# A change to a kernel

A Trainium2 kernel in raw Bass. Each change is traced through the code before it is run; then its result is given, and at the end why.

## The inputs

From the reference program:

~~~python
kernel_name = 'mk_recurrent_d1_jaxref_r4_da2846'
_drawn_inputs = setup_inputs
def setup_inputs(seed: int=0):
    np.random.seed(seed)
    _w = jnp.asarray
    def _L0_attn_setup():
        import jax, jax.numpy as jnp
        import numpy as np
        D_IN = 512
        D_OUT = 512
        NUM_HEADS = 16
        HEAD_DIM = D_OUT // NUM_HEADS
        BLOCK_SIZE = 512
        BATCH = 4
        key = jax.random.key(seed)
        k_x, k_q, k_k, k_v, k_o = jax.random.split(key, 5)
        scale = 1.0 / np.sqrt(D_IN)
        return {'x': jax.random.normal(k_x, (BATCH, BLOCK_SIZE, D_IN), dtype=jnp.float32), 'Wq': jax.random.normal(k_q, (D_OUT, D_IN), dtype=jnp.float32) * scale, 'Wk': jax.random.normal(k_k, (D_OUT, D_IN), dtype=jnp.float32) * scale, 'Wv': jax.random.normal(k_v, (D_OUT, D_IN), dtype=jnp.float32) * scale, 'Wo': jax.random.normal(k_o, (D_OUT, D_OUT), dtype=jnp.float32) * scale}
    _L0_attn_in = _L0_attn_setup()
    def _L0_ffn_setup():
        import jax, jax.numpy as jnp
        import numpy as np
        B, S, D, H = (4, 512, 512, 2048)
        def fwht(x):
            orig_shape = x.shape
            n = orig_shape[-1]
            x = x.reshape(-1, n)
            h = 1
            while h < n:
                xb = x.reshape(-1, n // (2 * h), 2, h)
                a = xb[:, :, 0, :]
                b = xb[:, :, 1, :]
                x = jnp.stack([a + b, a - b], axis=2).reshape(-1, n)
                h *= 2
            scale = jnp.asarray(1.0 / np.sqrt(n), dtype=x.dtype)
            return (x * scale).reshape(orig_shape)
        key = jax.random.key(seed)
        kx, k1, k2, k3 = jax.random.split(key, 4)
        x = jax.random.normal(kx, (B, S, D), dtype=jnp.float32)
        W1 = jax.random.normal(k1, (H, D), dtype=jnp.float32) * (1.0 / np.sqrt(D))
        W2 = jax.random.normal(k2, (D, H), dtype=jnp.float32) * (1.0 / np.sqrt(H))
        W3 = jax.random.normal(k3, (H, D), dtype=jnp.float32) * (1.0 / np.sqrt(D))
        return {'x': x, 'W1': W1, 'W2': W2, 'W3': W3}
    _L0_ffn_in = _L0_ffn_setup()
    _d = {'L0_attn_x': _L0_attn_in['x'], 'L0_attn_Wq': _L0_attn_in['Wq'], 'L0_attn_Wk': _L0_attn_in['Wk'], 'L0_attn_Wv': _L0_attn_in['Wv'], 'L0_attn_Wo': _L0_attn_in['Wo'], 'L0_ffn_W1': _L0_ffn_in['W1'], 'L0_ffn_W2': _L0_ffn_in['W2'], 'L0_ffn_W3': _L0_ffn_in['W3']}
    _x0 = _d['L0_attn_x']
    _d['L0_attn_x'] = jax.random.normal(jax.random.fold_in(jax.random.key(seed), 1), (2, 1024, 512), dtype=_x0.dtype)
    del _x0
    return _d
def setup_inputs(seed=0):
    import zlib
    import numpy as np
    out = dict(_drawn_inputs(seed))
    spreads = {}
    factors = {}
    for name, (base, spread) in spreads.items():
        noise = np.random.default_rng([zlib.crc32(name.encode()), seed]).standard_normal(out[name].shape)
        drawn = base * np.exp(spread * noise) if base else spread * noise
        out[name] = jnp.asarray(drawn.astype(out[name].dtype))
    for name, factor in factors.items():
        out[name] = (out[name] * factor).astype(out[name].dtype)
    return out
~~~

## The kernel

This version passes the check below. Parts that the changes do not touch are left out, as marked.

~~~python
import concourse.bass as bass
from concourse import mybir
from contextlib import ExitStack
F32 = mybir.dt.float32
F32R = mybir.dt.float32r
F16 = mybir.dt.float16
BF16 = mybir.dt.bfloat16
ALU = mybir.AluOpType
ACT = mybir.ActivationFunctionType
AX = mybir.AxisListType
P = 128
B, S, D = 2, 1024, 512
HID = 2048
NH, DH = 16, 32
KT = D // P
JT = HID // P
NT = S // P
W = 512
NC = S // W
TPC = W // P
# ... lines 21 to 23 left out
MASKED = -1e38
VC = 66
# ... lines 26 to 31 stand in the diff
NE, NP = 4, 8
SLOTS = NH * NS
# ... lines 34 to 39 left out
LOWEST = -3e38
COPY_AT = [7, 3]
# ... lines 42 to 48 stand in the diff
GMM = 3 * KT
FFN_ALL = NH * GROUPS * GMM
def ffn_upto(g):
    even, last = SLOTS - NS, SLOTS + 2
    if g < even:
        return FFN_PRE + (g + 1) * GROUPS * GMM // NS
    done = FFN_PRE + even * GROUPS * GMM // NS
    return min(FFN_ALL, done + (FFN_ALL - done) * (g + 1 - even) // (last + 1 - even))
# ... lines 57 to 63 stand in the diff
    with ctx:
        def sb(name, shape, dt, stack=ctx):
            return stack.enter_context(nc.sbuf_tensor(name, shape, dt))
# ... lines 67 to 70 left out
        ident = sb("ident", [P, P], F32)
        had_r = sb("had_r", [P, P], F32R)
        v_scale = sb("v_scale", [P, D], F32)
        v_unscale = sb("v_unscale", [P, KT], F32)
# ... lines 75 to 80 stand in the diff
        stats = sb("stats", [P, NT, 6], F32)
        mv = sb("mv", [P, NT, 2], F32)
# ... lines 83 to 90 left out
        with ExitStack() as r:
            qk_st = [sb(f"qk_st{i}", [P, 2, S], F32R, r) for i in (1, 2)]
        wo_hi = sb("wo_hi", [P, KT, D], F32R)
        wo_lo = sb("wo_lo", [P, KT, D], F32R)
# ... lines 95 to 112 stand in the diff
            p_hi = [sb(f"p_hi{i}", [P, W], F16, r) for i in range(NP)]
            p_lo = [sb(f"p_lo{i}", [P, W], F16, r) for i in range(NP)]
            gate_t = sb("gate_t", [P, W], F32, r)
            o_sb = [sb(f"o_sb{i}", [P, TPC, VN], F32, r) for i in range(NC)]
            rden = [sb(f"rden{i}", [P, TPC], F32, r) for i in range(NC)]
            qk_st.insert(0, sb("qk_st0", [P, 2, S], F32R, r))
# ... lines 119 to 129 stand in the diff
        SB = [bank("s0"), bank("s1")]
        M = bank("m", 2)
        X = bank("xs")
        O = bank("o")
# ... lines 134 to 138 left out
        split_hi, split_lo = sem("split_hi"), sem("split_lo")
# ... lines 140 to 143 left out
        proj_ps, proj_hi_done, proj_lo_done = (sem(n) for n in ("proj_ps", "proj_hi_done", "proj_lo_done"))
# ... lines 145 to 148 left out
        qk_stored = [sem(f"qk_stored{i}") for i in range(NB)]
        wht_loaded, wht_step, wht_stored = sem("wht_loaded"), sem("wht_step"), sem("wht_stored")
        ones_ready = sem("ones_ready")
# ... lines 152 to 154 left out
        scores_ps, exp_done, mask_done, p_hi_done, p_lo_done, pv_done = (
            sem(n) for n in ("scores_ps", "exp_done", "mask_done", "p_hi_done", "p_lo_done", "pv_done"))
        max_begun, mask_begun = sem("max_begun"), sem("mask_begun")
        o_copied, rden_done, sum_done, ctx_done = (
            sem(n) for n in ("o_copied", "rden_done", "sum_done", "ctx_done"))
        w13_in, w13_hi_done, w13_lo_done = sem("w13_in"), sem("w13_hi_done"), sem("w13_lo_done")
        ffn_ps, tanh_done, gate_done, hidden_done = (
# ... lines 162 to 169 stand in the diff
        h_hi_done = [sem(f"h_hi_done{i}") for i in range(2)]
# ... lines 171 to 178 left out
        NQ = 2 * KT
        def stage_no(b, i):
            return b * (NQ + JT) + i
        def split_no(b, i):
            return b * NQ + i
# ... lines 184 to 192 left out
        def end_phase(e, n):
            e.drain().then_inc(phase_done, 1)
            e.wait_ge(phase_done, ENGINES * n)
        QK_GROUPS = ([(c, m, o) for c in range(NC - 1) for m in range(2) for o in range(KT)]
                     + [(NC - 1, m, o) for o in range(KT) for m in range(2)])
        NQK = len(QK_GROUPS)
        NG = NQK + NT
# ... lines 200 to 206 stand in the diff
        def max_bank(t):
            return M[:].rearrange("p b w -> p (b w)") if t >= TPC else X[:, 0, :]
        def diagonal(s):
            c, k = STEPS[s]
            return k - c * TPC if k >= c * TPC else None
        def stacks_loaded(n):
# ... lines 213 to 221 stand in the diff
        def max_slots(j):
# ... lines 223 to 235 left out
        def _(sp):
            begin_at_one(sp, *y_stored)
            def load_weight(b, i):
                if i >= 3:
                    sp.wait_ge(split_lo, split_no(b, i) - 2)
# ... lines 241 to 254 left out
            def load_slab(s):
# ... lines 256 to 259 left out
            def store_slab(s):
# ... lines 261 to 267 stand in the diff
                    if i == KT + 1:
                        sp.dma_start(wv_raw[:], wv.rearrange("(k p) d -> p k d", p=P)).then_inc(wv_in, 16)
                if b == 0:
# ... lines 271 to 278 stand in the diff
                        step(slab)
                    if g == KT:
# ... lines 281 to 291 stand in the diff
                if b > 0:
# ... lines 293 to 298 left out
            def store_maxima(n):
                sp.wait_ge(m_lo_done, n + 1)
                for row, part in ((STACK, m_hi), (STACK + 1, m_lo)):
                    sp.dma_start(q_st[n % NH % 3][row:row + 1, :].rearrange("o (t p) -> o t p", p=P).bitcast(F32),
                                 part[:].bitcast(F32)).then_inc(m_in, 16)
            def heads(b):
                n0 = b * NH
                for j in range(NH):
                    n = n0 + j
                    if j + 2 < NH:
# ... lines 309 to 318 stand in the diff
                for half in range(2):
# ... lines 320 to 322 left out
                sp.wait_ge(p_lo_done, (n0 + NH) * NS)
                if b == 0:
                    sp.wait_ge(wht_stored, D // P * 16)
# ... lines 326 to 330 left out
            def tail(b):
                if b == 0:
                    for a in range(3, JT + 5):
# ... lines 334 to 336 left out
                        if a >= 5:
                            sp.wait_ge(g_lo_done, a - 4)
                            for part, src in ((0, g_hi), (1, g_lo)):
                                sp.dma_start(g_dram[part, :, a - 5, :].bitcast(F32),
# ... lines 341 to 346 stand in the diff
                    sp.dma_start(x_in[i][:], x[b, bass.ds(t * P, P), :]).then_inc(x_again[i], 16)
# ... lines 348 to 353 stand in the diff
                    sp.wait_ge(attn_ps, (b + 1) * NT)
# ... lines 355 to 365 left out
            load_slab(0)
# ... lines 367 to 377 stand in the diff
            pool.memset(causal[:], 0.0).then_inc(const_ready, 1)
            pool.wait_ge(const_ready, 2)
            pool.affine_select(out=ident[:], in_=ident[:], compare_op=ALU.not_equal, fill=1.0, base=0,
# ... lines 381 to 384 left out
            def slab_step(s, st, half, part):
                if s == D // P - 1:
                    src, dst = (wht_in[1], wht_in[0]) if st % 2 == 0 else (wht_in[0], wht_in[1])
                else:
                    src, dst = (wht_in[s % 2], wht_mid) if st % 2 == 0 else (wht_mid, wht_in[s % 2])
                h = 1 << st
                sv = src[:].rearrange("p (g two h) d -> p g two (h d)", two=2, h=h)
                dv = dst[:].rearrange("p (g two h) d -> p g two (h d)", two=2, h=h)
                n = JT // 2 // h
                if st == 0:
                    pool.wait_ge(wht_loaded, (s + 1) * 16)
                    if s == D // P - 1:
                        pool.wait_ge(wht_stored, s * 16)
                if s > 0 or st > 0:
                    pool.wait_ge(wht_step, s * 16 + st * 4)
                if n > 1:
                    at = (slice(None), slice(part * n // 2, (part + 1) * n // 2))
                    o, a, c = dv[at][:, :, half, :], sv[at][:, :, 0, :], sv[at][:, :, 1, :]
                else:
# ... lines 404 to 411 stand in the diff
            def mask(q):
                pool.wait_ge(exp_done, q + 1)
# ... lines 414 to 422 left out
            def combine(n, c):
                pool.wait_ge(o_copied, n * NC + c + 1)
                pool.tensor_tensor(o_sb[c][:, :, 0:DH], o_sb[c][:, :, 0:DH], o_sb[c][:, :, DH:2 * DH], ALU.add
                                   ).then_inc(sum_done, 1)
                pool.wait_ge(rden_done, n * NC + c + 1)
                pool.wait_ge(sum_done, n * NC + c + 1)
                j = n % NH
                pool.tensor_tensor(ctx_nat[:, c * TPC:(c + 1) * TPC, j * DH:(j + 1) * DH], o_sb[c][:, :, 0:DH],
                                   rden[c][:].unsqueeze(2).broadcast_to([P, TPC, DH]), ALU.mult
                                   ).then_inc(ctx_done, 1)
            def heads(b):
                for j in range(NH):
# ... lines 435 to 439 left out
                    if j + 1 < NH:
# ... lines 441 to 446 stand in the diff
                        mask(n * NS + s)
                        if b == 0 and 2 <= j < 10 and s >= NS - 2:
                            slab_step(D // P - 1, j // 2 - 1, j % 2, s - NS + 2)
                combine(b * NH + NH - 1, 1)
            for b in range(B):
                pool.memset(vparts[:, :, :, 2 * DH:VN], 1.0).then_inc(ones_ready, 1)
                if b == 0:
                    pool.memset(ones_r[:].bitcast(F32), 1.0).then_inc(ones_ready, 1)
                    pool.wait_ge(xn_done, NT)
                    transform_slab(0)
                    transform_slab(1)
# ... lines 458 to 468 stand in the diff
                k = stage_no(b, i)
                act.wait_ge(stage_in[k % 3], stage_count(k))
                act.activation(w_hi[i // KT][:, i % KT, :], stage[k % 3][:], ACT.Copy).then_inc(split_hi, 1)
            def split_wv(b, kt):
                act.wait_ge(wv_scaled, b * KT + kt + 1)
                act.activation(w_hi[2][:, kt, :], wv_raw[:, kt, :], ACT.Copy).then_inc(wv_hi_done, 1)
# ... lines 475 to 478 left out
            def project(b):
                def xt(t):
                    act.wait_ge(xt_ps, b * NT + t + 1)
                    act.activation(xt_hi[:, :, t * P:(t + 1) * P],
                                   SB[t % 2][:, 0, :].rearrange("p (k c) -> p k c", k=KT), ACT.Copy
                                   ).then_inc(xt_hi_done, 1)
# ... lines 485 to 491 stand in the diff
                    root(b, 0)
                for t in range(TPC):
# ... lines 494 to 508 left out
                if b == 0:
                    act.wait_ge(had_in, 16)
                    act.activation(had_r[:], had[:], ACT.Copy).then_inc(had_ready, 1)
                for t in range(NT):
                    g = NQK + t
                    act.wait_ge(proj_ps, b * NG + g + 1)
                    act.activation(vparts[:, t, :, 0:DH], group_bank(g).rearrange("p (h d) -> p h d", h=NH),
                                   ACT.Copy).then_inc(proj_hi_done, 1)
                    if t == MT_BEFORE - 1:
                        maxima_hi(b * NH)
            def exp(q):
# ... lines 520 to 523 left out
                act.activation(expd[q % NE][:, 0:end - need], SB[q % 2][:, 0, need - start:end - start],
                               ACT.Exp).then_inc(exp_done, 1)
            def probs_hi(q):
                n, s = divmod(q, NS)
                _, need, end = score_cols(*STEPS[s])
                act.wait_ge(exp_done, q + 1)
# ... lines 530 to 534 left out
            def copy_o(n, c):
                act.wait_ge(pv_done, n * NS + (NS if c else TPC))
# ... lines 537 to 539 left out
            def tanh(n, c):
                act.wait_ge(ffn_ps, n * GROUPS + 2 * c + 1)
                after(act, hidden_done, n * NC + c)
                act.activation(gate_t[:], F[0][:, 0, :], ACT.Tanh, scale=0.5).then_inc(tanh_done, 1)
            def w13_high(n):
                act.wait_ge(w13_in, (n + 1) * 16)
                after(act, ffn_ps, (n - 1) * GROUPS)
                act.activation(w13_hi[n % 2][:], w13[:], ACT.Copy).then_inc(w13_hi_done, 1)
            def wo_high(b, kt):
                if kt == 0:
                    act.wait_ge(scores_ps, (b * NH + NH - 2) * NS)
# ... lines 551 to 553 left out
            def maxima_hi(n):
                act.wait_ge(mt_ps, n + 1)
                after(act, m_in, n * 32)
                act.activation(m_hi[:], X[0:NT, 0, 0:P], ACT.Copy, scale=-1.0).then_inc(m_hi_done, 1)
# ... lines 558 to 563 stand in the diff
                        copy_o(n0 + j, 0)
                    if s == COPY_AT[1] and j > 0:
                        copy_o(n0 + j - 1, 1)
# ... lines 567 to 573 left out
                    if s == W13_AT and j + 1 < NH:
                        w13_high(n0 + j + 1)
                    if g in WO_PLAN:
# ... lines 577 to 582 stand in the diff
                        act.wait_ge(h_used[i], 1 + t + b * NT)
                        act.activation(h_hi[i][:], hidden[:, i * (JT // 2):(i + 1) * (JT // 2), bass.ds(t * P, P)],
                                       ACT.Copy).then_inc(h_hi_done[i], 1)
                def w2_high(a):
                    k = stage_no(0, NQ) + a
                    act.wait_ge(stage_in[k % 3], stage_count(k))
                    if a >= 2:
# ... lines 590 to 604 stand in the diff
                            for a in (2 * t, 2 * t + 1):
                                act.wait_ge(had_ps, a + 1)
                                act.activation(g_hi[:, a, :], F[a % 2][:, 0, :], ACT.Copy, scale=W2_SCALE
                                               ).then_inc(g_hi_done, 1)
                                if a + 2 < JT:
                                    w2_high(a + 2)
                    if t >= 1:
                        act.wait_ge(attn_ps, b * NT + t)
                        act.activation(ctx_nat[:, t - 1, :], M[:, (t - 1) % 2, :], ACT.Copy
                                       ).then_inc(attn_done, 1)
                def gate(tp, i):
                    act.wait_ge(h_used[1], 1 + tp * 2 + (i + 1 + b * NT))
                    act.wait_ge(y_stored[i], 1 + (tp + b * NT // 2) * 16)
                    act.activation(y[i][:], F[i][:, 0, :], ACT.Tanh, scale=0.5).then_inc(silu_t, 1)
# ... lines 619 to 626 left out
                gate(NT // 2 - 1, 0)
# ... lines 628 to 638 stand in the diff
            def split_weight(b, i):
                k = stage_no(b, i)
                dve.wait_ge(split_hi, split_no(b, i) + 1)
                hi, lo = w_hi[i // KT], w_lo[i // KT]
                dve.tensor_tensor(lo[:, i % KT, :], stage[k % 3][:], hi[:, i % KT, :].bitcast(F32),
                                  ALU.subtract).then_inc(split_lo, 1)
# ... lines 645 to 700 left out
            def project(b):
# ... lines 702 to 706 left out
                def qk(g):
                    dve.wait_ge(proj_hi_done, b * NG + g + 1)
                    ps, hi = group_bank(g), qk_hi[g % NB][:].bitcast(F32)
                    dve.scalar_tensor_tensor(qk_lo[g % NB][:], ps, SCALE if QK_GROUPS[g][1] == 0 else 1.0, hi,
                                             ALU.mult, ALU.subtract).then_inc(proj_lo_done, 1)
# ... lines 712 to 725 left out
                for g in range(TPC, NQK):
# ... lines 727 to 740 left out
                            scale_wv(b, kt)
# ... lines 742 to 749 stand in the diff
                        maxima(b * NH, r)
                    g = NQK + t
# ... lines 752 to 757 stand in the diff
                t = MAX_ORDER[r]
# ... lines 759 to 764 left out
            def maxima_lo(n):
                dve.wait_ge(m_hi_done, n + 1)
                dve.scalar_tensor_tensor(m_lo[:], X[0:NT, 0, 0:P], -1.0, m_hi[:].bitcast(F32), ALU.mult,
                                         ALU.subtract).then_inc(m_lo_done, 1)
            def probs_lo(q):
                _, need, end = score_cols(*STEPS[q % NS])
                dve.wait_ge(p_hi_done, q + 1)
                dve.tensor_tensor(p_lo[q % NP][:, 0:end - need], expd[q % NE][:, 0:end - need],
                                  p_hi[q % NP][:, 0:end - need], ALU.subtract).then_inc(p_lo_done, 1)
            def wo_low(b, kt):
                if kt == 0:
                    dve.wait_ge(scores_ps, (b * NH + NH - 1) * NS)
# ... lines 777 to 780 left out
            def denominators(n, c):
                dve.wait_ge(o_copied, n * NC + c + 1)
                dve.reciprocal(rden[c][:], o_sb[c][:, :, 2 * DH]).then_inc(rden_done, 1)
            def gate(n, c):
                dve.wait_ge(tanh_done, n * NC + c + 1)
                dve.scalar_tensor_tensor(gate_t[:], gate_t[:], 1.0, F[0][:, 0, :], ALU.add, ALU.mult
                                         ).then_inc(gate_done, 1)
            def hide(n, c):
                dve.wait_ge(gate_done, n * NC + c + 1)
                dve.wait_ge(ffn_ps, n * GROUPS + 2 * c + 2)
                if n == 3 * KT and c == 0:
                    dve.wait_ge(wht_stored, D // P * 16)
                dve.tensor_tensor(hidden[:, n % NH:n % NH + 1, c * W:(c + 1) * W], gate_t[:].unsqueeze(1),
                                  F[1][:], ALU.mult).then_inc(hidden_done, 1)
            def heads(b):
                n0 = b * NH
                for g in range(SLOTS + DRAIN):
# ... lines 798 to 806 left out
                    for jf, c, m in GROUP_PLAN.get(g - 1, []):
                        if m == 0:
                            gate(n0 + jf, c)
                        else:
                            hide(n0 + jf, c)
                    if g - 1 in WO_PLAN:
# ... lines 813 to 818 stand in the diff
                        dve.wait_ge(h_hi_done[i], t + (b * NT + 1))
                        dve.tensor_tensor(h_lo[i][:],
                                          hidden[:, i * (JT // 2):(i + 1) * (JT // 2), bass.ds(t * P, P)],
                                          h_hi[i][:].bitcast(F32), ALU.subtract).then_inc(h_lo_done[i], 1)
                def w2_low(a):
# ... lines 824 to 826 left out
                        dve.wait_ge(had_ps, a - 1)
# ... lines 828 to 839 stand in the diff
                        for a in (2 * t, 2 * t + 1):
# ... lines 841 to 859 left out
                dve.wait_ge(attn_done, (b + 1) * NT)
# ... lines 861 to 872 left out
                finish(NT // 2 - 1, 1)
# ... lines 874 to 884 stand in the diff
            def three(o, a_hi, a_lo, b_hi, b_lo, first, last):
# ... lines 886 to 888 left out
            def transpose_xn(b, t):
# ... lines 890 to 892 left out
                for kt in range(KT):
                    mm = pe.transpose(SB[t % 2][:, 0, kt * P:(kt + 1) * P], xb[:, t, kt * P:(kt + 1) * P],
                                      ident[:])
                mm.then_inc(xt_ps, 1)
            def project(b):
                def group(g):
                    if g >= 4:
                        pe.wait_ge(proj_lo_done, b * NG + g - 3)
                    o = group_bank(g)
                    if g < NQK:
                        c, m, r = QK_GROUPS[g]
                        pe.wait_ge(xt_lo_done, b * NT + (c + 1) * TPC)
                        pe.wait_ge(split_lo, split_no(b, (m + 1) * KT))
# ... lines 906 to 908 left out
                    for kt in range(KT):
# ... lines 910 to 915 left out
                        mm = three(o, *a, *v, kt == 0, kt == KT - 1)
# ... lines 917 to 943 left out
            def transpose_v_scale():
                pe.wait_ge(v_scale_step, 3)
                for kt in range(KT):
                    mm = pe.transpose(M[:, 1, kt * P:(kt + 1) * P], v_scale[:, kt * P:(kt + 1) * P], ident[:])
                mm.then_inc(unscale_ps, 1)
            def maxima(n, r):
# ... lines 950 to 957 left out
                for at in range(0, end, W):
                    width = min(W, max(end - at, 2 * P))
                    mm = pe.matmul(max_bank(t)[:, at:at + width], q[0:STACK, t * P:(t + 1) * P],
                                   k[0:STACK, at:at + width], start=True, stop=True)
                mm.then_inc(max_ps, 1)
            def transpose_maxima(n):
                pe.wait_ge(max_done, (n + 1) * NT)
                pe.transpose(X[0:NT, 0, 0:P], mx[n % 2][:], ident[:]).then_inc(mt_ps, 1)
            def scores(q):
# ... lines 967 to 972 left out
                pe.matmul(SB[q % 2][:, 0, 0:end - start], k_st[n % NH % 3][0:STACK + 2, k * P:(k + 1) * P],
                          q_st[n % NH % 3][0:STACK + 2, start:end], start=True, stop=True).then_inc(scores_ps, 1)
            def context(q):
# ... lines 976 to 981 stand in the diff
                v = vparts[:, k, n % NH, 0:VN]
                for t in range(need // P, end // P):
# ... lines 984 to 987 left out
                    mm = pe.matmul(o, p_lo[q % NP][:, at:at + P], v, start=False, stop=t == k,
                                   skip_group_check=True)
                mm.then_inc(pv_done, 1)
            def ffn(n, first, end):
                for i in range(first, end):
# ... lines 993 to 1001 left out
                    mm = pe.matmul(F[m][:, 0, :], w, v, start=k == 0, stop=k == GMM - 1)
                    if k == GMM - 1:
                        mm.then_inc(ffn_ps, 1)
# ... lines 1005 to 1010 stand in the diff
                    at = ffn_upto(g - 1)
# ... lines 1012 to 1018 left out
                    if g % 4 == 2 and 4 <= g < SLOTS + 4:
                        for q in range(g - 6, g - 2):
# ... lines 1021 to 1037 stand in the diff
                    pe.matmul(F[a % 2][:, 0, :], had_r[:], w2_hi[a % 2], start=True, stop=False)
                    pe.matmul(F[a % 2][:, 0, :], had_r[:], w2_lo[a % 2], start=False, stop=True
                              ).then_inc(had_ps, 1)
                def attention_out(t):
                    if t == 0:
                        pe.wait_ge(wo_lo_done, (b + 1) * KT)
                    pe.wait_ge(ct_lo_done, b * NT + t + 1)
                    if t >= 2:
                        pe.wait_ge(attn_done, b * NT + t - 1)
                    for kt in range(KT):
# ... lines 1048 to 1061 stand in the diff
                    for h in range(2):
                        pe.wait_ge(h_lo_done[h], t + (b * NT + 1))
                        for k in range(JT // 2):
                            j = h * (JT // 2) + k
                            mm = three(F[i][:, 0, :], h_hi[h][:, k, :], h_lo[h][:, k, :], g_hi[:, j, :],
                                       g_lo[:, j, :], j == 0, j == JT - 1)
                        mm.then_inc(h_used[h], 1)
                if b == 0:
                    pe.wait_ge(g_lo_done, JT)
# ... lines 1071 to 1076 left out
                    for t in range(2):
                        transpose_xn(b + 1, t)
# ... lines 1079 to 1089 stand in the diff
    from concourse.bass_utils import run_bass_kernel_spmd
    def tiles(w):
# ... lines 1092 to 1113 left out
~~~

## The check

Each version is built for the chip and then run in the instruction-level simulator with its race detector on. The run must end, and the outputs must be finite and agree with the reference within bounds. A version can fail by a data race, a semaphore race, a deadlock, NaN or inf, wrong values, a read of memory that it has not written, or a refusal by the build. The simulator fills memory that was never written with NaN and refuses most reads of bytes that still belong to an earlier tile. The race detector takes semaphore waits and drains, with what follows from them, as order. Queue order serves between TensorE's matmuls and transposes, except in the row-tile case below; on another engine it does not order a compute instruction's write after an earlier compute instruction's read, whatever the distance. It also counts as data races, when nothing orders them, two engines on one PSUM bank and 32-partition quadrant, reads included; two matmuls from different row tiles of one tiling mode into one bank and quadrant; and two Pool instructions in which different Q7 cores both read or both write the same 16 partitions, the cores being counted from each operand's start partition. A wait on an engine's compute instruction covers its earlier compute instructions. Most reads of SBUF or PSUM bytes last written under another tensor's name are refused, padding included.

## Change 1, to the kernel above

~~~diff
--- before.py
+++ after.py
@@ -26,6 +26,7 @@
 VN = 2 * DH + 1
 STACK = 3 * DH
 STACK_LOADS = 3 * 16
+QK_STORES = 2 * 16
 STEPS = [(c, k) for c in range(NC) for k in range(TPC * (c + 1))]
 NS = len(STEPS)
 MAX_ORDER = [7, 0, 6, 1, 5, 2, 4, 3]
@@ -42,7 +43,7 @@
 W13_AT = 2
 WO_AT = [0, 1, 12, 13]
 WV_AT = {9: (0, 1), 10: (2, 3)}
-MAX_BEFORE = {0: [0], 1: [1, 2], 2: [3, 4], 3: [5], 4: [6], 5: [7]}
+MAX_BEFORE = {1: [0], 2: [1, 2], 3: [3, 4], 4: [5, 6], 5: [7]}
 MT_BEFORE = 7
 NB = 4
 GROUPS = 4
@@ -57,7 +58,7 @@
 def ffn_slot(i):
     return next(g for g in range(-1, SLOTS + DRAIN) if ffn_upto(g) > i)
 def build(nc, x, wq, wk, wv, wo, w1w3, w2, hadamard, out):
-    stacks = nc.dram_tensor("qk_stacks", [2, 3, D, S], F32R, kind="Internal").ap()
+    qk_parts = nc.dram_tensor("qk_parts", [4, D, S], F32R, kind="Internal").ap()
     w2b_dram = nc.dram_tensor("w2_butterflied", [JT, P, D], F32, kind="Internal").ap()
     g_dram = nc.dram_tensor("w2_transformed", [2, P, JT, D], F32R, kind="Internal").ap()
     ctx = ExitStack()
@@ -75,6 +76,7 @@
         causal = sb("causal", [P, S], BF16)
         with ExitStack() as r:
             wv_raw = sb("wv_raw", [P, KT, D], F32, r)
+            wht_mid = sb("wht_mid", [P, JT, P], F32, r)
         ctx_nat = sb("ctx_nat", [P, NT, D], F32)
         w13 = sb("w13", [P, 2, D], F32)
         stage = [sb(f"stage{i}", [P, D], F32) for i in range(3)]
@@ -95,18 +97,17 @@
         with ExitStack() as r:
             xt_hi = sb("xt_hi", [P, KT, S], F32R, r)
             xt_lo = sb("xt_lo", [P, KT, S], F32R, r)
+            w13_hi0 = sb("w13_hi0", [P, 2, D], F32R, r)
+            w13_lo0 = sb("w13_lo0", [P, 2, D], F32R, r)
             vparts = sb("vparts", [P, NT, NH, VC], F16, r)
             mx = [sb(f"mx{i}", [P, NT], F32, r) for i in range(2)]
             m_hi = sb("m_hi", [NT, P], F32R, r)
             m_lo = sb("m_lo", [NT, P], F32R, r)
-            w13_hi0 = sb("w13_hi0", [P, 2, D], F32R, r)
-            w13_lo0 = sb("w13_lo0", [P, 2, D], F32R, r)
             with ExitStack() as q:
                 qk_hi = [sb(f"qk_hi{i}", [P, W], F32R, q) for i in range(NB)]
                 qk_lo = [sb(f"qk_lo{i}", [P, W], F32R, q) for i in range(NB)]
                 ones_r = sb("ones_r", [P, P], F32R, q)
                 had = sb("had", [P, P], F32, q)
-                wht_mid = sb("wht_mid", [P, JT, P], F32, q)
             w13_hi = [w13_hi0, sb("w13_hi1", [P, 2, D], F32R, r)]
             w13_lo = [w13_lo0, sb("w13_lo1", [P, 2, D], F32R, r)]
             expd = [*stage, sb("expd3", [P, W], F32, r)]
@@ -119,11 +120,11 @@
         q_st = [t[:, 0, :] for t in qk_st]
         k_st = [t[:, 1, :] for t in qk_st]
         g_hi = sb("g_hi", [P, JT, D], F32R)
+        ct_hi = [sb(f"ct_hi{i}", [P, KT, P], F32R) for i in range(2)]
+        ct_lo = [sb(f"ct_lo{i}", [P, KT, P], F32R) for i in range(2)]
         g_lo = sb("g_lo", [P, JT, D], F32R)
         h_hi = [sb(f"h_hi{i}", [P, JT // 2, P], F32R) for i in range(2)]
         h_lo = [sb(f"h_lo{i}", [P, JT // 2, P], F32R) for i in range(2)]
-        ct_hi = [sb(f"ct_hi{i}", [P, KT, P], F32R) for i in range(2)]
-        ct_lo = [sb(f"ct_lo{i}", [P, KT, P], F32R) for i in range(2)]
         x_in = [sb(f"x_in{i}", [P, D], F32) for i in range(2)]
         y = [sb(f"y{i}", [P, D], F32) for i in range(2)]
         F = [bank("f0"), bank("f1")]
@@ -162,8 +163,8 @@
             sem(n) for n in ("ffn_ps", "tanh_done", "gate_done", "hidden_done"))
         ct_ps, ct_hi_done, ct_lo_done, attn_ps, attn_done = (
             sem(n) for n in ("ct_ps", "ct_hi_done", "ct_lo_done", "attn_ps", "attn_done"))
-        w2_hi, w2_lo = ([v[1][:].rearrange("p k c -> p (k c)")[:, i * D:(i + 1) * D] for i in range(2)]
-                        for v in (h_hi, h_lo))
+        w2_hi, w2_lo = ([v[:].rearrange("p k c -> p (k c)")[:, i * D:(i + 1) * D] for i in range(2)]
+                        for v in (h_hi[1], h_lo[0]))
         had_ready, w2_hi_done, w2_lo_done = sem("had_ready"), sem("w2_hi_done"), sem("w2_lo_done")
         had_ps, g_hi_done, g_lo_done, g_stored, g_in = (
             sem(n) for n in ("had_ps", "g_hi_done", "g_lo_done", "g_stored", "g_in"))
@@ -200,7 +201,7 @@
         FIRST_HEAD_GROUP = NQK - 2 * KT + 1
         FIRST_STACK = FIRST_HEAD_GROUP + 2
         def group_bank(g):
-            return (F[0], F[1], O, X if g < NQK else SB[0])[g % 4][:, 0, :]
+            return (F[0], F[1], O if g < NQK else SB[0], X if g < NQK else O)[g % 4][:, 0, :]
         def score_cols(c, k):
             need, end = max(c * W, k * P), (c + 1) * W
             return min(need, end - 2 * P), need, end
@@ -213,9 +214,9 @@
             b, j = divmod(n, NH)
             return (b * len(range(j % 3, NH, 3)) + j // 3 + 1) * STACK_LOADS
         def load_stack(sp, n):
-            for part in range(3):
+            for part, of in enumerate((slice(0, 3, 2), slice(0, 4, 3), slice(1, 3))):
                 sp.dma_start(qk_st[n % NH % 3][part * DH:(part + 1) * DH].bitcast(F32),
-                             stacks[:, part, n % NH * DH:(n % NH + 1) * DH, :].rearrange("w d s -> d w s").bitcast(F32)
+                             qk_parts[of, n % NH * DH:(n % NH + 1) * DH, :].rearrange("w d s -> d w s").bitcast(F32)
                              ).then_inc(stack_in[n % NH % 3], 16)
         def masks_before(n, s):
             return n * NT + sum(diagonal(i) is not None for i in range(s))
@@ -261,7 +262,7 @@
                 sp.wait_ge(wht_step, (s + 1) * 16)
                 sp.dma_start(w2b_dram[:, :, s * P:(s + 1) * P].rearrange("a p d -> p a d"), wht_in[s % 2][:]
                              ).then_inc(wht_stored, 16)
-            SLABS = {9: (store_slab, 0), 11: (load_slab, 2), 15: (store_slab, 1)}
+            SLABS = {9: (store_slab, 0), 12: (load_slab, 2), 15: (store_slab, 1)}
             def project(b):
                 for i in range(3, NQ):
                     load_weight(b, i)
@@ -271,8 +272,8 @@
                     load_slab(1)
                 for g, (c, m, o) in enumerate(QK_GROUPS):
                     sp.wait_ge(proj_lo_done, b * NG + g + 1)
-                    for part, src in enumerate((qk_hi, qk_lo, qk_hi) if m else (qk_hi, qk_hi, qk_lo)):
-                        sp.dma_start(stacks[m, part, o * P:(o + 1) * P, c * W:(c + 1) * W].bitcast(F32),
+                    for part, src in enumerate((qk_hi, qk_lo)):
+                        sp.dma_start(qk_parts[2 * m + part, o * P:(o + 1) * P, c * W:(c + 1) * W].bitcast(F32),
                                      src[g % NB][:].bitcast(F32)).then_inc(qk_stored[g % NB], 16)
                     if b == 0 and g in SLABS:
                         step, slab = SLABS[g]
@@ -281,11 +282,11 @@
                         load_w13(b * NH)
                     if g == FIRST_STACK:
                         for i in range(NB):
-                            sp.wait_ge(qk_stored[i], (b * (NQK // NB) + (FIRST_HEAD_GROUP - i) // NB + 1) * 48)
+                            sp.wait_ge(qk_stored[i], (b * (NQK // NB) + (FIRST_HEAD_GROUP - i) // NB + 1) * QK_STORES)
                         load_stack(sp, b * NH)
                         load_stack(sp, b * NH + 1)
                 for i in range(NB):
-                    sp.wait_ge(qk_stored[i], (b + 1) * (NQK // NB) * 48)
+                    sp.wait_ge(qk_stored[i], (b + 1) * (NQK // NB) * QK_STORES)
                 load_w13(b * NH + 1)
                 if b == 0:
                     load_slab(3)
@@ -309,10 +310,10 @@
                         after(sp, scores_ps, n * NS)
                         load_stack(sp, n + 2)
                         load_w13(n + 2)
+                    if j + 1 < NH:
+                        store_maxima(n + 1)
                     if b == 0 and j == 0:
                         store_slab(2)
-                    if j + 1 < NH:
-                        store_maxima(n + 1)
                     if b == 0 and j == 10:
                         store_slab(D // P - 1)
                 sp.wait_ge(w13_lo_done, 4 * (n0 + NH))
@@ -341,6 +342,7 @@
                                              src[:, a - 5, :].bitcast(F32)).then_inc(g_stored, 16)
                 else:
                     sp.wait_ge(g_stored, 2 * JT * 16)
+                    sp.wait_ge(pv_done, B * NH * NS)
                     for part, dst in ((0, g_hi), (1, g_lo)):
                         sp.dma_start(dst[:].bitcast(F32), g_dram[part].bitcast(F32)).then_inc(g_in, 16)
                 def load_x(t, i):
@@ -348,6 +350,7 @@
                 def store_y(tp, i):
                     sp.wait_ge(y_done[i], tp + (b * NT // 2 + 1))
                     sp.dma_start(out[b, bass.ds((tp * 2 + i) * P, P), :], y[i][:]).then_inc(y_stored[i], 16)
+                sp.wait_ge(ctx_done, (b + 1) * NH * NC)
                 load_x(0, 0)
                 load_x(1, 1)
                 if b + 1 < B:
@@ -367,11 +370,9 @@
             sp.dma_start(had[:], hadamard).then_inc(had_in, 16)
             for b in range(B):
                 project(b)
-                end_phase(sp, 3 * b + 1)
                 heads(b)
-                end_phase(sp, 3 * b + 2)
                 tail(b)
-                end_phase(sp, 3 * b + 3)
+                end_phase(sp, b + 1)
         @block.gpsimd
         def _(pool):
             pool.memset(ident[:], 0.0).then_inc(const_ready, 1)
@@ -404,8 +405,8 @@
                     at = slice(part * h * P // 2, (part + 1) * h * P // 2)
                     o, a, c = dv[:, :, half, at], sv[:, :, 0, at], sv[:, :, 1, at]
                 pool.tensor_tensor(o, a, c, ALU.subtract if half else ALU.add).then_inc(wht_step, 1)
-            def transform_slab(s):
-                for st in range(4):
+            def transform_slab(s, stages=4):
+                for st in range(stages):
                     for half in range(2):
                         for part in range(2):
                             slab_step(s, st, half, part)
@@ -441,6 +442,8 @@
                         for piece in range(4):
                             pool.wait_ge(exp_done, n * NS + 4 + piece)
                             w13_low(n + 1, piece)
+                            if n == 0:
+                                slab_step(2, 3, piece // 2, piece % 2)
                     mask(n * NS + 2 * TPC)
                     combine(n, 0)
                     for s in range(2 * TPC + 1, NS):
@@ -458,11 +461,9 @@
                 for piece in range(4):
                     w13_low(b * NH, piece)
                 if b == 0:
-                    transform_slab(2)
-                end_phase(pool, 3 * b + 1)
+                    transform_slab(2, 3)
                 heads(b)
-                end_phase(pool, 3 * b + 2)
-                end_phase(pool, 3 * b + 3)
+                end_phase(pool, b + 1)
         @block.scalar
         def _(act):
             def split_weight(b, i):
@@ -485,7 +486,7 @@
                 def qk(g):
                     act.wait_ge(proj_ps, b * NG + g + 1)
                     if b > 0 or g >= NB:
-                        act.wait_ge(qk_stored[g % NB], (b * NQK + g) // NB * 48)
+                        act.wait_ge(qk_stored[g % NB], (b * NQK + g) // NB * QK_STORES)
                     act.activation(qk_hi[g % NB][:], group_bank(g), ACT.Copy,
                                    scale=SCALE if QK_GROUPS[g][1] == 0 else 1.0).then_inc(proj_hi_done, 1)
                 if b == 0:
@@ -558,6 +559,9 @@
             def heads(b):
                 n0 = b * NH
                 act.preload_act_table(ACT.Exp)
+                act.wait_ge(split_lo, split_no(b, NQ))
+                for i in range(NB):
+                    act.wait_ge(qk_stored[i], (b + 1) * (NQK // NB) * QK_STORES)
                 for g in range(SLOTS + DRAIN):
                     j, s = divmod(g, NS)
                     if s == COPY_AT[0] and j < NH:
@@ -577,6 +581,14 @@
                         wo_high(b, WO_PLAN[g])
                     if g - 1 in MT_PLAN:
                         maxima_hi(n0 + MT_PLAN[g - 1])
+                    if g >= SLOTS + 2 and g - SLOTS - 2 < 2:
+                        ct_high(b, g - SLOTS - 2)
+            def ct_high(b, t):
+                act.wait_ge(ct_ps, b * NT + t + 1)
+                if t >= 2:
+                    act.wait_ge(attn_ps, b * NT + t - 1)
+                act.activation(ct_hi[t % 2][:], SB[t % 2][:, 0, :].rearrange("p (k c) -> p k c", k=KT),
+                               ACT.Copy).then_inc(ct_hi_done, 1)
             def tail(b):
                 def hidden_hi(t, halves=(0, 1)):
                     for i in halves:
@@ -590,15 +602,13 @@
                         act.wait_ge(had_ps, a - 1)
                     act.activation(w2_hi[a % 2], stage[k % 3][:], ACT.Copy).then_inc(w2_hi_done, 1)
                 if b == 0:
+                    act.wait_ge(pv_done, NH * NS)
                     w2_high(0)
                     w2_high(1)
                 for t in range(NT + 1):
                     if t < NT:
-                        act.wait_ge(ct_ps, b * NT + t + 1)
-                        if t >= 2:
-                            act.wait_ge(attn_ps, b * NT + t - 1)
-                        act.activation(ct_hi[t % 2][:], SB[t % 2][:, 0, :].rearrange("p (k c) -> p k c", k=KT),
-                                       ACT.Copy).then_inc(ct_hi_done, 1)
+                        if t + 2 < NT:
+                            ct_high(b, t + 2)
                         if t == NT - 1:
                             hidden_hi(0, (0,))
                         if b == 0:
@@ -628,11 +638,9 @@
                 gate(NT // 2 - 1, 1)
             for b in range(B):
                 project(b)
-                end_phase(act, 3 * b + 1)
                 heads(b)
-                end_phase(act, 3 * b + 2)
                 tail(b)
-                end_phase(act, 3 * b + 3)
+                end_phase(act, b + 1)
         @block.vector
         def _(dve):
             begin_at_one(dve, *silu_a)
@@ -742,8 +750,6 @@
                     if g - 2 in WV_AT:
                         for kt in WV_AT[g - 2]:
                             split_wv(b, kt)
-                    if g >= NQK - 3:
-                        dve.memset(k_st[g - (NQK - 3)][STACK:STACK + 2, :].bitcast(F32), 1.0).then_inc(ones_ready, 1)
                 for t in range(NT):
                     heads_of = lambda v: v.rearrange("p (h d) -> p h d", h=NH)
                     for r in MAX_BEFORE.get(t, []):
@@ -752,6 +758,8 @@
                     dve.wait_ge(proj_hi_done, b * NG + g + 1)
                     dve.tensor_tensor(vparts[:, t, :, DH:2 * DH], heads_of(group_bank(g)), vparts[:, t, :, 0:DH],
                                       ALU.subtract).then_inc(proj_lo_done, 1)
+                    if t >= NT - 3:
+                        dve.memset(k_st[t - (NT - 3)][STACK:STACK + 2, :].bitcast(F32), 1.0).then_inc(ones_ready, 1)
                     if t == MT_BEFORE - 1:
                         maxima_lo(b * NH)
             def maxima(n, r):
@@ -813,6 +821,12 @@
                         wo_low(b, WO_PLAN[g - 1])
                     if g - 1 in MT_PLAN:
                         maxima_lo(n0 + MT_PLAN[g - 1])
+                    if g >= SLOTS + 2 and g - SLOTS - 2 < 2:
+                        ct_low(b, g - SLOTS - 2)
+            def ct_low(b, t):
+                dve.wait_ge(ct_hi_done, b * NT + t + 1)
+                dve.tensor_tensor(ct_lo[t % 2][:], SB[t % 2][:, 0, :].rearrange("p (k c) -> p k c", k=KT),
+                                  ct_hi[t % 2][:].bitcast(F32), ALU.subtract).then_inc(ct_lo_done, 1)
             def tail(b):
                 def hidden_lo(t, halves=(0, 1)):
                     for i in halves:
@@ -828,12 +842,12 @@
                     dve.tensor_tensor(w2_lo[a % 2], stage[k % 3][:], w2_hi[a % 2].bitcast(F32), ALU.subtract
                                       ).then_inc(w2_lo_done, 1)
                 if b == 0:
+                    dve.wait_ge(hidden_done, NH * NC)
                     w2_low(0)
                     w2_low(1)
                 for t in range(NT):
-                    dve.wait_ge(ct_hi_done, b * NT + t + 1)
-                    dve.tensor_tensor(ct_lo[t % 2][:], SB[t % 2][:, 0, :].rearrange("p (k c) -> p k c", k=KT),
-                                      ct_hi[t % 2][:].bitcast(F32), ALU.subtract).then_inc(ct_lo_done, 1)
+                    if t + 2 < NT:
+                        ct_low(b, t + 2)
                     if t == NT - 1:
                         hidden_lo(0, (0,))
                     if b == 0:
@@ -874,11 +888,9 @@
             dve.wait_ge(const_ready, 4)
             for b in range(B):
                 project(b)
-                end_phase(dve, 3 * b + 1)
                 heads(b)
-                end_phase(dve, 3 * b + 2)
                 tail(b)
-                end_phase(dve, 3 * b + 3)
+                end_phase(dve, b + 1)
         @block.tensor
         def _(pe):
             begin_at_one(pe, *h_used)
@@ -976,6 +988,8 @@
                 n, s = divmod(q, NS)
                 c, k = STEPS[s]
                 _, need, end = score_cols(c, k)
+                if s == 0 and n % NH == 0:
+                    pe.wait_ge(proj_lo_done, (n // NH + 1) * NG)
                 if k == 0:
                     after(pe, o_copied, n * NC + c)
                 pe.wait_ge(p_lo_done, q + 1)
@@ -1005,6 +1019,7 @@
             def heads(b):
                 n0 = b * NH
                 pe.wait_ge(ones_ready, 4 * (b + 1) + 1)
+                pe.wait_ge(proj_lo_done, (b + 1) * NG - 1)
                 for g in range(SLOTS + DRAIN):
                     if g < SLOTS:
                         scores(n0 * NS + g)
@@ -1021,17 +1036,25 @@
                             context(n0 * NS + q)
                     if g in MT_PLAN:
                         transpose_maxima(n0 + MT_PLAN[g])
+                    if g == SLOTS + 1:
+                        pe.wait_ge(ctx_done, (n0 + NH - 1) * NC + 1)
+                        pe.wait_ge(exp_done, (n0 + NH) * NS)
+                        for t in range(2):
+                            transpose_ctx(b, t)
+            def transpose_ctx(b, t):
+                if t >= 2:
+                    pe.wait_ge(ct_lo_done, b * NT + t - 1)
+                if t == TPC:
+                    pe.wait_ge(ctx_done, (b + 1) * NH * NC)
+                for kt in range(KT):
+                    mm = pe.transpose(SB[t % 2][:, 0, kt * P:(kt + 1) * P],
+                                      ctx_nat[:, t, kt * P:(kt + 1) * P], ident[:])
+                mm.then_inc(ct_ps, 1)
             def tail(b):
-                def transpose(t):
-                    if t >= 2:
-                        pe.wait_ge(ct_lo_done, b * NT + t - 1)
-                    for kt in range(KT):
-                        mm = pe.transpose(SB[t % 2][:, 0, kt * P:(kt + 1) * P],
-                                          ctx_nat[:, t, kt * P:(kt + 1) * P], ident[:])
-                    mm.then_inc(ct_ps, 1)
                 def hadamard_128(a):
                     if a == 0:
                         pe.wait_ge(had_ready, 1)
+                        pe.wait_ge(hidden_done, NH * NC)
                     pe.wait_ge(w2_lo_done, a + 1)
                     if a >= 2:
                         pe.wait_ge(g_lo_done, a - 1)
@@ -1048,14 +1071,13 @@
                         mm = three(M[:, t % 2, :], ct_hi[t % 2][:, kt, :], ct_lo[t % 2][:, kt, :],
                                    wo_hi[:, kt, :], wo_lo[:, kt, :], kt == 0, kt == KT - 1)
                     mm.then_inc(attn_ps, 1)
-                transpose(0)
                 for t in range(NT):
-                    if t + 1 < NT:
-                        transpose(t + 1)
+                    attention_out(t)
+                    if t + 2 < NT:
+                        transpose_ctx(b, t + 2)
                     if b == 0:
                         hadamard_128(2 * t)
                         hadamard_128(2 * t + 1)
-                    attention_out(t)
                 def down(tp, i):
                     t = tp * 2 + i
                     pe.wait_ge(silu_a[i], 1 + tp + b * NT // 2)
@@ -1079,11 +1101,9 @@
             pe.wait_ge(const_ready, 4)
             for b in range(B):
                 project(b)
-                end_phase(pe, 3 * b + 1)
                 heads(b)
-                end_phase(pe, 3 * b + 2)
                 tail(b)
-                end_phase(pe, 3 * b + 3)
+                end_phase(pe, b + 1)
 def kernel(L0_attn_x, L0_attn_Wq, L0_attn_Wk, L0_attn_Wv, L0_attn_Wo, L0_ffn_W1, L0_ffn_W2, L0_ffn_W3):
     import numpy as np
     import concourse.bacc as bacc
~~~

### Trace

1. Hunks in order.
 - `QK_STORES = 2 * 16`; `MAX_BEFORE` shifted one V group later.
 - DRAM `stacks` [2,3,D,S] becomes `qk_parts` [4,D,S].
 - `wht_mid` moves beside `wv_raw`, under `ctx_nat`; `w13_hi0`/`w13_lo0` move ahead of `vparts`; `ct_hi`/`ct_lo` move between `g_hi` and `g_lo`.
 - `w2_hi`, `w2_lo`: from `h_hi[1]`, `h_lo[1]` to `h_hi[1]`, `h_lo[0]`.
 - `group_bank`: V groups use F0, F1, SB0, O.
 - `load_stack` slices parts; slab 2 loads at group 12; stores drop to two per group; `store_maxima` precedes `store_slab(2)`.
 - SP tail waits `pv_done` and `ctx_done`; phase barriers shrink to one per batch on every engine.
 - Pool: slab 2 stage 3 moves into head 0.
 - ACT, DVE, PE: first two context transposes and their splits move into the heads loop; new waits there. PE tail puts `attention_out(t)` before the transposes and the Hadamard.
 - DVE ones memsets move to the last three V groups.

2. `qk_parts` indices. Stores go to `2 * m + part`: q_hi 0, q_lo 1, k_hi 2, k_lo 3. `slice(0, 3, 2)` gives (0,2) = q_hi,k_hi; `slice(0, 4, 3)` gives (0,3) = q_hi,k_lo; `slice(1, 3)` gives (1,2) = q_lo,k_hi. These are the three products of the old stacks. NQK=16, NB=4, so each `qk_stored[i]` ends batch 0 at 4*32=128, and `(b + 1) * (NQK // NB) * QK_STORES` is 128. Counts agree.

3. V banks without a barrier. Group 19 takes O, last held by group 14; the wait `g - 3` = 16 has groups 0 to 15 finished. Heads: `pe.wait_ge(proj_lo_done, (b + 1) * NG - 1)` is 23, so group 22 in SB0 is done before `scores(0)`; group 23 in O is met by the wait for 24 before the first context. F0 and F1 (groups 20, 21) are covered by PE's wait for 22 at the end of `project`. The PSUM handover holds.

4. `ctx_nat` is 16 KiB over `wv_raw` (8 KiB) and `wht_mid` (8 KiB). Does Pool write `ctx_nat` while its own stage 3 still reads `wht_mid`? Stage 3 of slab 2 runs in head 0 before `combine(0, 0)`, and the write in combine follows `pool.wait_ge(sum_done, ...)`, a later Pool instruction, covering them. `wv_raw` readers on ACT and DVE precede `o_copied` and `rden_done`. Closed.

5. Heads buffers over project buffers. `w13_hi1`, `w13_lo1`, `expd3` and `p_hi0..5` lie over `qk_hi`/`qk_lo`; ACT waits all `qk_stored` at the top of heads, and Pool's piece waits `exp_done`, which follows. `p_hi6` falls near `ones_r` and `had`; `probs_hi` waits ACT's own `exp_done`, covering the `had` copy, and `scores_ps` covers PE's read of `ones_r`. `stage` as `expd` is covered by `split_lo` reaching 8.

6. `ones_ready`. Per batch one Pool memset and three DVE memsets, plus one in batch 0: 5, then 9, which is `4 * (b + 1) + 1`. The memset rows 96:98 are disjoint from the loads' rows 0:96.

7. Early context transposes. At g=193 PE waits `ctx_done` 31, which is combine(15,0), whose contexts q up to 183 were issued at g=186; and `exp_done` 192 frees SB. No cycle appears: ACT meets `ct_ps` at g=194. `ct_hi` lies over `w13_hi0`, last used by head 14, whose FFN is issued by g=179 under `ffn_upto`; `ct_ps` covers it. Tiles 0 and 1 of `ctx_nat` need only c=0, and t==4 waits the full count.

8. Tail loads. `load_x` lands on `qk_st0` after `ctx_done`, which follows every score. `g_in` lands on xt and on vparts through part of `p_hi` after `pv_done` 384. The placement of the final FFN matmuls relative to the last context is in left-out lines 1012 to 1018; the visible order (`at = ffn_upto(g-1)` ahead of the contexts) does not contradict it.

9. `w2_lo` in `h_lo[0]`. Each slice is 512 fp32, 2 KiB, and `h_lo[0]` is 8*128*4 = 4 KiB, so the two halves fill it. First trips: `w2_high(0)` waits `pv_done` 192, and `w2_low(0)` waits `hidden_done` 32, so `p_lo` and `gate_t` beneath are free. Middle trip t=3: DVE processes a=6,7; `w2_low(8)` waits `had_ps` 7, so Hadamard 6 has read its slot. Sound there.

10. Last trip t=7. DVE's order is `if t == NT - 1: hidden_lo(0, (0,))`, then `if b == 0:` the a=14,15 work. `hidden_lo` for half 0 writes all of `h_lo[0][:]`. Slots 0 and 1 hold `w2_lo` for a=14 and a=15, written at t=6. PE reads them in `pe.matmul(F[a % 2][:, 0, :], had_r[:], w2_lo[a % 2], ...)` inside `hadamard_128(14)` and `(15)`, issued after `attention_out(7)`. Does anything hold the DVE write until those reads end?

11. The only wait in front of it is `dve.wait_ge(h_hi_done[i], t + (b * NT + 1))` = 1. ACT raises that in `hidden_hi(0, (0,))` at its own t=7, ahead of its waits for `had_ps` 15 and 16. That instruction waits `h_used[0]` 1, already met by `begin_at_one`. ACT's preceding waits reach `had_ps` 14 (a=13) and, at t=6, `attn_ps` 6. DVE's own latest relevant wait is in `w2_low(15)`, `had_ps` 14. None reaches `had_ps` 15 or 16. `ct_low` is skipped at t=7 since 9 is not below 8, so it adds no wait.

12. Could PE instead be forced ahead by queue position? PE must first take `attention_out(7)`, and each engine has its own stream synchronized only through semaphores, per the Trainium skill's architecture page. Hadamard 14 and 15 wait `w2_lo_done` 15 and 16, which orders them after the `w2_low` writes only. So the DVE write and the PE reads are unordered on every schedule. `w2_hi` in `h_hi[1]` is not hit, since half 0 writes `h_hi[0]`; the same operation would have missed the former `h_lo[1]` too. Both views belong to the same tensor, so a name refusal does not come first.

13. Weighing: index, count, bank and barrier replacements close on quoted waits, and no deadlock was found. The certain fault is DVE's `hidden_lo(0, (0,))` in batch 0 against PE's reads of `w2_lo` for a=14 and 15. The overwrite could also spoil `g_hi` and `g_lo`, but the race detector would be expected to report the unordered pair first.

Verdict before the run: it fails with a data race (chance of passing: 4 in 100).

### Result

The version failed with a data race.

~~~text
RaceCondition: Single-core race (core 0)
WRITE(h_lo0) without proper synchronization with prior op READ(h_lo0) which is PE instruction #2806, but this WRITE is only synchronized with PE instructions through #2792.
Prior Instruction I-12243 :  PE Matmult out=[dt.float32@f0_set:[[512, 128], [1, 512]]] in=[dt.float32r@h_lo0_set:[[1024, 128], [1, 512]], dt.float32r@had_r_set:[[128, 128], [1, 128]]] start_tensor_calc=False stop_tensor_calc=True tile_size=(128, 128) tile_position=(0, 0)  update:S[had_ps]++1
Current Instruction I-7221 : DVE TensorTensor wait:S[h_hi_done0]>=1 out=[dt.float32r@h_lo0_set:[[1024, 128], [1, 1024]]] in=[dt.float32@hidden_set:[[16384, 128], [1024, 8], [1, 128]], dt.float32@h_hi0_set:[[1024, 128], [1, 1024]]] op=AluOpType.subtract  update:S[h_lo_done0]++1
~~~

## Trying a fix

Step 10 found this fault, with steps 11 and 12: the WRITE(h_lo0) is DVE's batch 0 `hidden_lo(0, (0,))`, and PE #2806 is a Hadamard matmul reading `w2_lo` there, with DVE covered only through #2792. The repair must wait for `had_ps` at `JT`; keeping `h_lo[0]` avoids putting `w2_lo` back over `o_sb`.

~~~diff
--- before.py
+++ after.py
@@ -850,4 +850,5 @@
                         ct_low(b, t + 2)
                     if t == NT - 1:
+                        dve.wait_ge(had_ps, JT)
                         hidden_lo(0, (0,))
                     if b == 0:
~~~

`had_ps` 16 follows both last reads of `w2_lo`. Hadamard 14 and 15 need `w2_lo_done` 15 and 16 and `g_lo_done` 13 and 14, which DVE's work through t=6 should supply, so the new wait likely closes no cycle. In batch 1 the count already stands. `w2_hi` shares no bytes with half 0. No space changes. The main risk is a second race that this one hid, in the early context transposes or at the removed barriers. Chance of passing: 77 in 100.

The patched version passed the check.

The run confirms that the added `had_ps` wait closes the race and neither deadlocks nor uncovers another fault; the patched version was not run on a chip. It cures the fault, and gives up the overlap of batch 0's first half-0 low split with Hadamard 14 and 15. In "putting `w2_lo` back over `o_sb`" only "back" is wrong: before the change `h_lo[1]` lay over `p_lo`, and only in the changed layout does it lie over part of `gate_t` and over `o_sb`. The supply through t=6 rested on left-out lines, as "likely" said.

## Why change 1 failed

The deciding lines are in the code: DVE's write of `h_lo[0]` must be ordered after PE's last read of `w2_lo` there, and no wait ahead of it reached that read. Before the change `v[1]` kept `w2_lo` in `h_lo[1]`, which the early half-0 write does not touch. The Trainium skill's architecture page calls unsynced access by independent engines a real hazard, so a chip could multiply by overwritten data (not run).

The trace in hindsight. The forecast before the run was right, and by the real cause. Steps 10 to 12 decide it and hold. Step 1 is inexact on `MAX_BEFORE`: entries 0 to 5 move one V group later, but 6 and 7 stay at t=4 and t=5. The result settles that no name refusal or deadlock came before the race, and the pass of the patched version settles that the rest of the change stands in this check. Step 9's middle trip rests on left-out DVE lines for the call `w2_low(8)`, and step 8 admits that the order of the last FFN matmuls is left out. Spoiled `g_hi` and `g_lo` in step 13 remain not run.

To carry over. When a scratch view is moved into another half of a buffer pair, find the later writes by other code to any of its bytes and check that each is ordered, directly or through other waits, after the last read of the scratch, including on the final trip.
